# A change to a kernel

A Trainium2 kernel in raw Bass. Each change is traced through the code before it is run; then its result is given, and at the end why.

## The inputs

The reference program's inputs, by name, type and shape:

~~~text
x: float32 [4, 1024, 256]
ctx_1024: float32 [4, 77, 256]
fside_Bx16xSxS2_0: float32 [4, 16, 1024, 77]
L0_xattn_Wq: float32 [256, 256]
L0_xattn_bq: float32 [256]
L0_xattn_Wk: float32 [256, 256]
L0_xattn_bk: float32 [256]
L0_xattn_Wv: float32 [256, 256]
L0_xattn_bv: float32 [256]
L0_xattn_W1: float32 [256, 256]
L0_xattn_b1: float32 [256]
L0_xattn_W2: float32 [256, 256]
L0_xattn_b2: float32 [256]
L0_xattn_W3: float32 [256, 256]
L0_xattn_b3: float32 [256]
L0_xattn_gamma: float32 [1]
L1_xattn_wq: float32 [256, 1024]
L1_xattn_bq: float32 [1024]
L1_xattn_wk: float32 [256, 1024]
L1_xattn_bk: float32 [1024]
L1_xattn_wv: float32 [256, 1024]
L1_xattn_bv: float32 [1024]
L1_xattn_wo: float32 [1024, 256]
L1_xattn_bo: float32 [256]
L1_xattn_ln_g: float32 [256]
L1_xattn_ln_b: float32 [256]
~~~

## The kernel

This version passes the check below. Parts that the changes do not touch are left out, as marked.

~~~python
from contextlib import ExitStack
import concourse.bass as bass
from concourse import mybir
F32 = mybir.dt.float32
F32R = mybir.dt.float32r
ALU = mybir.AluOpType
ACT = mybir.ActivationFunctionType
AX = mybir.AxisListType
P = 128
NB, SEQ, D = 4, 1024, 256
KEYS, HEADS, DK = 77, 16, 64
DC = D // P
TILES = SEQ // P
GROUP = 4
GROUPS = TILES // GROUP
PAIRS = HEADS // 2
HK = HEADS * KEYS
HKP = -(-HK // P) * P
CH = HKP // P
PW = 2 * KEYS
AK = NB * KEYS
BANK = 512
SCORE_PAIRS = [(0, 3), (3, 6), (6, 8)]
SCORE_COLS = [(a * PW, b * PW) for a, b in SCORE_PAIRS]
PT_FILLS = [(0, 4), (4, 8), (8, 10)]
PT_BANK = [0, 1, 0]
HALVES = [(0, HEADS // 2), (HEADS // 2, HEADS)]
SLOTS = 4
YSLOTS = 4
VSTRIDE = P + PW
VWIDTH = P + PAIRS * VSTRIDE
SCALE = DK ** -0.5
EPS = 1e-6
VO_FILLS = CH // 2
VO_IN_STEP = [range(0, 3), range(3, VO_FILLS)]
assert SCALE == 0.125 and CH == PT_FILLS[-1][1]
C_BK0, C_BV0, C_BQ0, C_BQ1, C_BK1, C_BV1 = 0, 2, 4, 6, 14, 22
NCOLS = 30
R_BV0, R_B1, R_B2, R_B3, R_LNG, R_LNB = range(6)
def build(nc, x, xT, cT, fside, wq0, wk0T, wv0T, w1T, w2T, w3T, wqT, wk, wv, wo, cols, rows, bo, gamma, ident_in, out):
    x_v = x.rearrange("(b g i p) d -> p b g i d", b=NB, g=GROUPS, i=GROUP)
    xT_v = xT.rearrange("(c p) n -> p c n", p=P)
    f_v = fside.rearrange("(t p) n -> p t n", p=P)
    out_v = out.rearrange("(t p) n -> p t n", p=P)
    with ExitStack() as ctx:
        def sb(name, shape, dt=F32):
            return ctx.enter_context(nc.sbuf_tensor(name, shape, dt))
        def sem(name):
            return ctx.enter_context(nc.semaphore(name))
# ... lines 50 to 56 left out
        vvs_hi = sb("vvs_hi", [P, NB * BANK], F32R)
        vvs_lo = sb("vvs_lo", [P, NB * BANK], F32R)
        ln_gb = sb("ln_gb", [P, 2, D])
        ident = sb("ident", [P, P])
# ... lines 61 to 75 left out
        x1T_hi = sb("x1T_hi", [P, TILES, D], F32R)
        x1T_lo = sb("x1T_lo", [P, TILES, D], F32R)
        xrow = sb("xrow", [P, TILES * D])
        xT_sb = sb("xT_sb", [P, DC, SEQ])
        attn = sb("attn", [P, TILES * P])
        aT_hi = sb("aT_hi", [P, TILES, P], F32R)
        aT_lo = sb("aT_lo", [P, TILES, P], F32R)
        work = sb("work", [P, (YSLOTS + 4) * D])
        y = work[:, 0:YSLOTS * D].rearrange("p (s d) -> p s d", s=YSLOTS)
        th = work[:, YSLOTS * D:(YSLOTS + 2) * D].rearrange("p (s d) -> p s d", s=2)
        o_sb = work[:, (YSLOTS + 2) * D:(YSLOTS + 4) * D].rearrange("p (s d) -> p s d", s=2)
# ... lines 87 to 97 left out
        wv_sb = fs[:, DC * HEADS * DK:2 * DC * HEADS * DK].rearrange("p (c n) -> p c n", c=DC)
        w123 = xrow[:, 0:3 * DC * D].rearrange("p (w n) -> p w n", w=3)
        wsum = attn[:, 0:DC * D]
        wk0_sb = work[:, 0:DC * D].rearrange("p (c n) -> p c n", c=DC)
        wv0_sb = work[:, DC * D:2 * DC * D].rearrange("p (c n) -> p c n", c=DC)
        wq0_sb = work[:, 2 * DC * D:3 * DC * D].rearrange("p (c n) -> p c n", c=DC)
        vvs_raw = work[:, 3 * DC * D:3 * DC * D + BANK]
        kT0 = blk_v[:, 0:DC * AK].rearrange("p (c n) -> p c n", c=DC)
        vT0 = blk_v[:, DC * AK:2 * DC * AK].rearrange("p (c n) -> p c n", c=DC)
        cT_sb = rb1[:, 0:DC * AK].rearrange("p (c n) -> p c n", c=DC)
        bias_rows = blk_k[:, 0:4 * D].rearrange("p (r d) -> p r d", r=4)
        bq0_rep = rb1[:, DC * AK:DC * AK + DC * P].rearrange("p (c n) -> p c n", c=DC)
        ps = [ctx.enter_context(nc.psum_tensor(f"bank{i}", [P, BANK], F32)) for i in range(8)]
        S_BANK, T_BANK, O_BANK, E_BANK, X_BANK = ps[0:3], ps[3:5], ps[5], ps[6], ps[7]
        L0_BANK = [E_BANK, X_BANK]
        X1T_BANK = [O_BANK, T_BANK[1]]
        ld_ctx, ld_w0, ld_wkv, ld_w123, ld_vec, ld_w1 = (sem(f"ld_{n}") for n in ("ctx", "w0", "wkv", "w123", "vec", "w1"))
        f_loaded = [sem(f"f_loaded{i}") for i in range(SLOTS)]
        xT_loaded = sem("xT_loaded")
        x_loaded = [sem(f"x_loaded{g}") for g in range(GROUPS)]
        out_stored = [sem(f"out_stored{i}") for i in range(YSLOTS)]
        consts_set, wsum_ready, su_filled, su_act, su_dve = (sem(n) for n in ("consts_set", "wsum_ready", "su_filled", "su_act", "su_dve"))
        vvs_step, pads_set = sem("vvs_step"), sem("pads_set")
        vvs_chain, pool_chain = sem("vvs_chain"), sem("pool_chain")
        energy_filled, g_filled, rb_filled, attnT_filled = (sem(n) for n in ("energy_filled", "g_filled", "rb_filled", "attnT_filled"))
        l0_filled, x1T_filled, vo_filled = (sem(n) for n in ("l0_filled", "x1T_filled", "vo_filled"))
        scores_filled, pT_filled, out_filled = (sem(n) for n in ("scores_filled", "pT_filled", "out_filled"))
        blk_k_ready, g_hi_ready, exp0_done, aT_hi_ready = (sem(n) for n in ("blk_k_ready", "g_hi_ready", "exp0_done", "aT_hi_ready"))
        tanh_ready, x1T_hi_ready, vo_hi_ready, pT_hi_ready, exp_done = (sem(n) for n in ("tanh_ready", "x1T_hi_ready", "vo_hi_ready", "pT_hi_ready", "exp_done"))
        blk_v_ready, e_biased, negmax0_ready, rsum0_ready, g_lo_ready = (sem(n) for n in ("blk_v_ready", "e_biased", "negmax0_ready", "rsum0_ready", "g_lo_ready"))
        rb1_ready, aT_lo_ready, gated, x1T_lo_ready, vo_lo_ready = (sem(n) for n in ("rb1_ready", "aT_lo_ready", "gated", "x1T_lo_ready", "vo_lo_ready"))
        s_biased, negmax_ready, rsum_ready, pT_lo_ready = (sem(n) for n in ("s_biased", "negmax_ready", "rsum_ready", "pT_lo_ready"))
        y_summed, y_stats, y_meanvar, var_ready, y_normed = (sem(n) for n in ("y_summed", "y_stats", "y_meanvar", "var_ready", "y_normed"))
        attn_ready, x1_ready, f_biased, probs_ready = (sem(n) for n in ("attn_ready", "x1_ready", "f_biased", "probs_ready"))
        rstd_ready, y_scaled, y_final = (sem(n) for n in ("rstd_ready", "y_scaled", "y_final"))
        def f_slot(s, a=0, b=HK):
            return fs[:, (s % SLOTS) * HKP + a:(s % SLOTS) * HKP + b]
        SETUP = ([("kT0", i, "act") for i in range(DC)] + [("vT0", i, "dve") for i in range(DC)]
                 + [kv for j in range(PAIRS) for kv in (("kh", j, "act"), ("vh", j, "dve"))]
                 + [("m", i, "act") for i in range(DC)] + [("rb0", 0, "dve")] + [("vvs", b, "dve") for b in range(NB)])
        N_SETUP = len(SETUP)
        N_PADS_EARLY, N_PADS = 5, 9
        HEAD_WEIGHTS_USED = 2 * DC + 2 * PAIRS
        def evacuated(i):
            who = SETUP[i][2]
            return (su_act if who == "act" else su_dve), sum(w == who for _, _, w in SETUP[:i + 1])
        block = ctx.enter_context(nc.Block())
        @block.sync
        def _(sp):
            def load_xT(b):
                sp.dma_start(xT_sb[:, :, :], xT_v[:, :, bass.ds(b * SEQ, SEQ)]).then_inc(xT_loaded, 16)
            def load_x(b, g):
                sp.dma_start(xrow[:, g * GROUP * D:(g + 1) * GROUP * D].rearrange("p (i d) -> p i d", i=GROUP),
                             x_v[:, bass.ds(b, 1), g, :, :].rearrange("p b i d -> p (b i) d")).then_inc(x_loaded[g], 16)
            def load_f(b, s):
                sp.dma_start(f_slot(s), f_v[:, bass.ds(b * TILES + s, 1), :].rearrange("p t n -> p (t n)")).then_inc(f_loaded[s % SLOTS], 16)
            def store(b, s):
                sp.wait_ge(y_final, b * TILES + s + 1)
                sp.dma_start(out_v[:, bass.ds(b * TILES + s, 1), :].rearrange("p t n -> p (t n)"),
                             y[:, s % YSLOTS, :]).then_inc(out_stored[s % YSLOTS], 16)
            def batch(b, first, last):
                if not first:
                    store(b - 1, 5)
                    store(b - 1, 6)
                    sp.wait_ge(y_summed, b * TILES)
                    load_x(b, 1)
                    store(b - 1, 7)
                for s in range(TILES):
                    if s >= 2:
                        sp.wait_ge(pT_filled, 3 * (b * TILES + s - 1))
                        if s + 2 < TILES:
                            load_f(b, s + 2)
                        elif not last:
                            load_f(b + 1, s + 2 - TILES)
                    elif s + 2 < TILES:
                        if not first:
                            sp.wait_ge(pT_filled, 3 * (b * TILES + s - 1))
                        load_f(b, s + 2)
                    if s == 0 and not last:
                        sp.wait_ge(energy_filled, GROUPS * (b + 1))
                        load_xT(b + 1)
                    if s >= 3:
                        store(b, s - 3)
                    if s == 6 and not last:
                        sp.wait_ge(y_summed, b * TILES + 4)
                        load_x(b + 1, 0)
# ... lines 184 to 209 left out
        def _(pe):
            mm = nc.tensor.matmul
            def three_pass(dst, a_hi, a_lo, b_hi, b_lo, start, stop):
                mm(dst, a_hi, b_hi, start=start, stop=False)
                mm(dst, a_hi, b_lo, start=False, stop=False)
                return mm(dst, a_lo, b_hi, start=False, stop=stop)
            def setup():
                pe.wait_ge(ld_ctx, 16)
                pe.wait_ge(ld_w0, 48)
                for i, (what, n, _) in enumerate(SETUP):
# ... lines 220 to 231 left out
                    for c in range(DC):
# ... lines 233 to 237 left out
                        elif what == "kh":
                            ins = mm(dst[:, 0:AK], wk_sb[:, c, n * P:(n + 1) * P], cT_sb[:, c, :], start=first, stop=last)
                        elif what == "vh":
                            ins = mm(dst[:, 0:AK], wv_sb[:, c, n * P:(n + 1) * P], cT_sb[:, c, :], start=first, stop=last)
                        elif what == "m":
                            ins = mm(dst[:, 0:AK], wq0_sb[:, c, n * P:(n + 1) * P], kT0[:, c, :], start=first, stop=last)
                        elif what == "rb0":
                            ins = mm(dst[:, 0:AK], bq0_rep[:, c, :], kT0[:, c, :], start=first, stop=last)
                        elif what == "vvs":
                            ins = mm(dst[0:KEYS, 0:D], cT_sb[:, c, n * KEYS:(n + 1) * KEYS], wv0_sb[:, c, :], start=first, stop=last)
                    if what == "vvs":
                        for c in range(DC):
                            ins = mm(dst[0:KEYS, D:2 * D], vT0[:, c, n * KEYS:(n + 1) * KEYS], wsum[:, c * D:(c + 1) * D],
                                     start=c == 0, stop=c == DC - 1)
                    ins.then_inc(su_filled, 1)
            def energy(b, g, prev):
                if prev:
                    pe.wait_ge(gated, b * TILES - 1 + g)
                for i in range(GROUP):
                    for c in range(DC):
                        ins = mm(L0_BANK[g][:, i * P:(i + 1) * P], xT_sb[:, c, (g * GROUP + i) * P:(g * GROUP + i + 1) * P],
                                 m_all[:, c, bass.ds(b * KEYS, P)], start=c == 0, stop=c == DC - 1)
                ins.then_inc(energy_filled, 1)
            def g_fill(b, n, prev):
                c, k = n // 3, n % 3
                if c == 0 and prev:
                    pe.wait_ge(s_biased, 3 * b * TILES - 2 + k)
                elif c:
                    pe.wait_ge(g_lo_ready, b * 6 + n - 2)
                a, e = SCORE_PAIRS[k]
                for pr in range(a, e):
                    ins = mm(S_BANK[k][:, (pr - a) * PW:(pr - a + 1) * PW], wqT_sb[:, pr, c * P:(c + 1) * P],
                             blk_k[:, pr * PW:(pr + 1) * PW], start=True, stop=True)
                ins.then_inc(g_filled, 1)
            def rb_fill(b, k):
                pe.wait_ge(g_lo_ready, b * 6 + 4 + k)
                a, e = SCORE_PAIRS[k]
                for pr in range(a, e):
                    ins = mm(S_BANK[k][:, (pr - a) * PW:(pr - a + 1) * PW], bq_rep[:, pr, :],
                             blk_k[:, pr * PW:(pr + 1) * PW], start=True, stop=True)
                ins.then_inc(rb_filled, 1)
            def attnT(b, g):
                pe.wait_ge(e_biased, b * GROUPS + g + 1)
                pe.wait_ge(attn_ready, b * GROUPS + g + 1)
                for i in range(GROUP):
                    ins = nc.tensor.transpose(L0_BANK[g][:, i * P:(i + 1) * P], attn[:, (g * GROUP + i) * P:(g * GROUP + i + 1) * P], ident[:, :])
                ins.then_inc(attnT_filled, 1)
            def l0_out(b, i):
                if i < 2:
                    pe.wait_ge(aT_lo_ready, b * GROUPS + i + 1)
                else:
                    pe.wait_ge(gated, b * TILES + i - 1)
                v = bass.ds(b * BANK, BANK)
                three_pass(L0_BANK[i % 2][:, :], aT_hi[:, i, :], aT_lo[:, i, :], vvs_hi[:, v], vvs_lo[:, v], True, True).then_inc(l0_filled, 1)
            def x1T(b, i, prev):
                pe.wait_ge(x1_ready, b * TILES + i + 1)
                if i >= 2:
                    pe.wait_ge(x1T_lo_ready, b * TILES + i - 1)
                elif prev and i == 0:
                    pe.wait_ge(y_summed, b * TILES)
                elif prev:
                    pe.wait_ge(pT_lo_ready, 3 * b * TILES - 1)
                for c in range(DC):
                    ins = nc.tensor.transpose(X1T_BANK[i % 2][:, c * P:(c + 1) * P], xrow[:, i * D + c * P:i * D + (c + 1) * P], ident[:, :])
                ins.then_inc(x1T_filled, 1)
            def vo_fill(b, n, prev):
                if n == 0:
                    pe.wait_ge(blk_v_ready, b + 1)
                    if prev:
                        pe.wait_ge(pT_lo_ready, 3 * b * TILES)
                elif n == 1:
                    pe.wait_ge(x1T_lo_ready, (b + 1) * TILES)
                else:
                    pe.wait_ge(vo_lo_ready, b * VO_FILLS + n - 1)
                for half in range(2):
                    c = 2 * n + half
                    dst = T_BANK[n % 2][:, half * D:(half + 1) * D]
                    pairs = [pr for pr in range(PAIRS) if pr * PW < (c + 1) * P and (pr + 1) * PW > c * P]
                    for pr in pairs:
                        at = P + pr * VSTRIDE + c * P - pr * PW
                        ins = mm(dst, blk_v[:, at:at + P], wo_sb[:, pr, :], start=pr == pairs[0], stop=c > 0 and pr == pairs[-1])
                    if c == 0:
                        ins = mm(dst, sel_h0[:, :], bo_sb[:, :], start=False, stop=True)
                ins.then_inc(vo_filled, 1)
            def scores(b, s, k, first_tile_of_batch):
                if k == 0:
                    pe.wait_ge(x1T_lo_ready, b * TILES + s + 1)
                if first_tile_of_batch:
                    pe.wait_ge(rb1_ready, 3 * b + k + 1)
                    if k == 0:
                        pe.wait_ge(g_lo_ready, (b + 1) * 6)
                else:
                    pe.wait_ge(s_biased, 3 * (b * TILES + s) - 2 + k)
                a, e = SCORE_COLS[k]
                for c in range(DC):
                    ins = three_pass(S_BANK[k][:, 0:e - a], x1T_hi[:, s, c * P:(c + 1) * P], x1T_lo[:, s, c * P:(c + 1) * P],
                                     g_hi[:, c, a:e], g_lo[:, c, a:e], c == 0, c == DC - 1)
                ins.then_inc(scores_filled, 1)
            def pT(b, s, k):
                at = 3 * (b * TILES + s)
                if k < 2:
                    pe.wait_ge(probs_ready, 2 * (b * TILES + s) + k + 1)
                if k == 2:
                    pe.wait_ge(pT_lo_ready, at + 1)
                elif s == 0 and k == 0:
                    pe.wait_ge(vo_lo_ready, (b + 1) * VO_FILLS)
                elif s > 0:
                    pe.wait_ge(pT_lo_ready, at - (0 if k == 0 else 1))
                c0, c1 = PT_FILLS[k]
                for c in range(c0, c1):
# ... lines 348 to 350 left out
            def pv(b, s, k):
                pe.wait_ge(pT_lo_ready, 3 * (b * TILES + s) + k + 1)
                if k == 0 and s == 0:
                    pe.wait_ge(x1T_lo_ready, (b + 1) * TILES)
                elif k == 0:
                    pe.wait_ge(y_summed, b * TILES + s)
                c0, c1 = PT_FILLS[k]
                for c in range(c0, c1):
                    ins = three_pass(O_BANK[:, 0:D], pt_hi[:, c, :], pt_lo[:, c, :], vo_hi[:, c, :], vo_lo[:, c, :], c == 0, c == CH - 1)
                if k == 2:
                    ins.then_inc(out_filled, 1)
            def head(b, prev, cur):
                if cur:
                    pe.wait_ge(xT_loaded, 16 * (b + 1))
                    energy(b, 0, prev)
                    energy(b, 1, prev)
                if prev:
                    pT(b - 1, 6, 0)
                    pT(b - 1, 6, 1)
                if cur:
                    pe.wait_ge(blk_k_ready, b + 1)
                    for n in range(3):
                        g_fill(b, n, prev)
                if prev:
                    pT(b - 1, 6, 2)
                if cur:
                    for n in range(3, 6):
                        g_fill(b, n, prev)
                if prev:
                    for k in range(3):
                        pv(b - 1, 6, k)
                if cur:
                    attnT(b, 0)
                if prev:
                    pT(b - 1, 7, 0)
                    pT(b - 1, 7, 1)
                if cur:
                    rb_fill(b, 0)
                    rb_fill(b, 1)
                if prev:
                    pT(b - 1, 7, 2)
                if cur:
                    rb_fill(b, 2)
                    attnT(b, 1)
                if prev:
                    for k in range(3):
                        pv(b - 1, 7, k)
                if cur:
                    for i in range(TILES):
                        l0_out(b, i)
                        if i:
                            x1T(b, i - 1, prev)
                    x1T(b, TILES - 1, prev)
            def batch(b, prev):
                head(b, prev, True)
                for s in range(TILES):
                    if s < 2:
                        for k in range(3):
                            scores(b, s, k, s == 0)
                        for n in VO_IN_STEP[s]:
                            vo_fill(b, n, prev)
                        continue
                    pT(b, s - 2, 0)
                    scores(b, s, 0, False)
                    pT(b, s - 2, 1)
                    scores(b, s, 1, False)
                    pT(b, s - 2, 2)
                    pv(b, s - 2, 0)
                    scores(b, s, 2, False)
                    pv(b, s - 2, 1)
                    pv(b, s - 2, 2)
# ... lines 422 to 433 left out
        def _(act):
            copy = nc.scalar.copy
            act.dma_start(ident[:, :], ident_in).then_inc(ld_vec, 16)
            act.dma_start(cols_sb[:, :], cols).then_inc(ld_vec, 16)
            act.dma_start(small[:, 0:1], gamma.partition_broadcast(P)).then_inc(ld_vec, 16)
            act.dma_start(bias_rows, rows[R_BV0:R_B3 + 1, :].partition_broadcast(P)).then_inc(ld_vec, 16)
            act.dma_start(ln_gb[:, :, :], rows[R_LNG:R_LNB + 1, :].partition_broadcast(P)).then_inc(ld_vec, 16)
            act.dma_start(bo_sb[:, :], bo).then_inc(ld_vec, 16)
            def setup():
                act.wait_ge(ld_vec, 96)
                for c in range(DC):
                    ins = copy(bq0_rep[:, c, :], cols_sb[:, C_BQ0 + c:C_BQ0 + c + 1].broadcast_to([P, P]))
                ins.then_inc(consts_set, 1)
                for pr in range(PAIRS):
                    copy(bq_rep[:, pr, :], cols_sb[:, C_BQ1 + pr:C_BQ1 + pr + 1].broadcast_to([P, P]))
                act.wait_ge(pads_set, N_PADS_EARLY)
                for i, (what, n, who) in enumerate(SETUP):
                    src = ps[i % 8][:, 0:AK]
                    if what == "vvs":
                        act.wait_ge(vvs_step, 3 * n + 1)
                        copy(vvs_hi[0:KEYS, n * BANK:(n + 1) * BANK], vvs_raw[0:KEYS, :]).then_inc(vvs_step, 1)
                        continue
                    if who != "act":
                        continue
                    act.wait_ge(su_filled, i + 1)
                    if what == "kT0":
                        ins = nc.scalar.activation(kT0[:, n, :], src, ACT.Identity, bias=cols_sb[:, C_BK0 + n:C_BK0 + n + 1])
                    elif what == "kh":
                        if n == 0:
                            act.wait_ge(wsum_ready, 1)
                        ins = nc.scalar.activation(kh_all[:, n, :], src, ACT.Identity, bias=bk8[:, n:n + 1], scale=SCALE)
                    else:
                        ins = copy(m_all[:, n, 0:AK], src)
                    ins.then_inc(su_act, 1)
            def blk_k_copy(b, prev):
                if prev:
                    act.wait_ge(rb_filled, 3 * b)
                view = blk_k[:, :].rearrange("p (r n) -> p r n", r=PAIRS)
                copy(view[0:DK, :, 0:KEYS], kh_all[0:DK, :, bass.ds(b * KEYS, KEYS)])
                copy(view[DK:P, :, KEYS:PW], kh_all[DK:P, :, bass.ds(b * KEYS, KEYS)]).then_inc(blk_k_ready, 1)
            def g_split(b, n):
                c, k = n // 3, n % 3
                a, e = SCORE_COLS[k]
                act.wait_ge(g_filled, b * 6 + n + 1)
                copy(g_hi[:, c, a:e], S_BANK[k][:, 0:e - a]).then_inc(g_hi_ready, 1)
            def vo_split(b, n):
                act.wait_ge(vo_filled, b * VO_FILLS + n + 1)
                copy(vo_hi[:, 2 * n:2 * n + 2, :].rearrange("p c n -> p (c n)"), T_BANK[n % 2][:, :]).then_inc(vo_hi_ready, 1)
            def exp0(b, g):
                act.wait_ge(negmax0_ready, b * GROUPS + g + 1)
                for i in range(g * GROUP, (g + 1) * GROUP):
                    e = attn[:, i * P:i * P + KEYS]
                    ins = nc.scalar.activation(e, e, ACT.Exp, bias=negmax0[:, i:i + 1], accum_out=sums0[:, i:i + 1])
                ins.then_inc(exp0_done, 1)
            def aT_split(b, g):
                act.wait_ge(attnT_filled, b * GROUPS + g + 1)
                copy(aT_hi[:, g * GROUP:(g + 1) * GROUP, :].rearrange("p i n -> p (i n)"), L0_BANK[g][:, :]).then_inc(aT_hi_ready, 1)
            def tanh(b, i):
                act.wait_ge(l0_filled, b * TILES + i + 1)
                nc.scalar.activation(th[:, i % 2, :], L0_BANK[i % 2][:, D:2 * D], ACT.Tanh, scale=0.5).then_inc(tanh_ready, 1)
            def x1T_split(b, i):
                act.wait_ge(x1T_filled, b * TILES + i + 1)
                copy(x1T_hi[:, i, :], X1T_BANK[i % 2][:, 0:D]).then_inc(x1T_hi_ready, 1)
            def pT_split(b, s, k):
                c0, c1 = PT_FILLS[k]
                act.wait_ge(pT_filled, 3 * (b * TILES + s) + k + 1)
                copy(pt_hi[:, c0:c1, :].rearrange("p c n -> p (c n)"), T_BANK[PT_BANK[k]][:, 0:(c1 - c0) * P]).then_inc(pT_hi_ready, 1)
            def exp(b, s, h0, h1):
                if h0 == 0:
                    act.wait_ge(negmax_ready, b * TILES + s + 1)
                for h in range(h0, h1):
                    e = f_slot(s, h * KEYS, (h + 1) * KEYS)
                    ins = nc.scalar.activation(e, e, ACT.Exp, bias=negmax[:, s % 2, h:h + 1], accum_out=sums[:, s % 2, h:h + 1])
                    if h + 1 in (HALVES[0][1], HALVES[1][1]):
                        ins.then_inc(exp_done, 1)
            def head(b, prev, cur):
                if cur:
                    blk_k_copy(b, prev)
                if prev:
                    pT_split(b - 1, 6, 0)
                    pT_split(b - 1, 6, 1)
                    exp(b - 1, 7, 0, 2)
                if cur:
                    for n in range(3):
                        g_split(b, n)
                if prev:
                    pT_split(b - 1, 6, 2)
                if cur:
                    exp0(b, 0)
                    for n in range(3, 6):
                        g_split(b, n)
                if prev:
                    exp(b - 1, 7, 2, 16)
                if cur:
                    exp0(b, 1)
                    aT_split(b, 0)
                if prev:
                    for k in range(3):
                        pT_split(b - 1, 7, k)
                if cur:
                    aT_split(b, 1)
                    for i in range(TILES):
                        tanh(b, i)
                        if i:
                            x1T_split(b, i - 1)
                    x1T_split(b, TILES - 1)
            def batch(b, prev):
                head(b, prev, True)
                for s in range(TILES):
                    if s == 0:
                        for n in VO_IN_STEP[0]:
                            vo_split(b, n)
                        continue
                    if s == 1:
                        exp(b, 0, 0, HALVES[0][1])
                        for n in VO_IN_STEP[1]:
                            vo_split(b, n)
                        exp(b, 0, HALVES[1][0], HEADS)
                        continue
                    pT_split(b, s - 2, 0)
                    exp(b, s - 1, 0, 2)
                    pT_split(b, s - 2, 1)
                    exp(b, s - 1, 2, 5)
                    pT_split(b, s - 2, 2)
                    exp(b, s - 1, 5, HEADS)
            setup()
            act.wait_ge(su_dve, 2 * DC // 2 + PAIRS)
            act.wait_ge(pads_set, N_PADS)
            batch(0, False)
            with act.Fori(1, NB) as b:
# ... lines 564 to 566 left out
        def _(dve):
            v = nc.vector
            def setup():
# ... lines 570 to 581 left out
                for i, (what, n, who) in enumerate(SETUP):
# ... lines 583 to 592 left out
                    else:
# ... lines 594 to 600 left out
                        v.tensor_tensor(vvs_lo[0:KEYS, n * BANK:(n + 1) * BANK], vvs_raw[0:KEYS, :],
                                        vvs_hi[0:KEYS, n * BANK:(n + 1) * BANK], ALU.subtract).then_inc(vvs_step, 1)
                        continue
                    ins.then_inc(su_dve, 1)
            def blk_v_copy(b, prev):
                if prev:
                    dve.wait_ge(vo_filled, b * VO_FILLS)
                view = blk_v[:, P:].rearrange("p (r n) -> p r n", r=PAIRS)
                v.tensor_copy(view[0:DK, :, 0:KEYS], vh_all[0:DK, :, bass.ds(b * KEYS, KEYS)])
                v.tensor_copy(view[DK:P, :, KEYS:PW], vh_all[DK:P, :, bass.ds(b * KEYS, KEYS)]).then_inc(blk_v_ready, 1)
            def energy(b, g):
                e = attn[:, g * GROUP * P:(g + 1) * GROUP * P].rearrange("p (i n) -> p i n", i=GROUP)[:, :, 0:KEYS]
                dve.wait_ge(energy_filled, b * GROUPS + g + 1)
                v.tensor_tensor(e, L0_BANK[g][:, :].rearrange("p (i n) -> p i n", i=GROUP)[:, :, 0:KEYS],
                                rb0[:, bass.ds(b * KEYS, KEYS)].unsqueeze(1).broadcast_to([P, GROUP, KEYS]), ALU.add).then_inc(e_biased, 1)
                dve.wait_ge(e_biased, b * GROUPS + g + 1)
                v.tensor_reduce(negmax0[:, g * GROUP:(g + 1) * GROUP], e, AX.X, ALU.max, negate=True).then_inc(negmax0_ready, 1)
            def rsum0_of(b, g):
                dve.wait_ge(exp0_done, b * GROUPS + g + 1)
                v.reciprocal(rsum0[:, g * GROUP:(g + 1) * GROUP], sums0[:, g * GROUP:(g + 1) * GROUP]).then_inc(rsum0_ready, 1)
            def g_split(b, n):
                c, k = n // 3, n % 3
                a, e = SCORE_COLS[k]
                dve.wait_ge(g_hi_ready, b * 6 + n + 1)
                v.tensor_tensor(g_lo[:, c, a:e], S_BANK[k][:, 0:e - a], g_hi[:, c, a:e], ALU.subtract).then_inc(g_lo_ready, 1)
            def rb_copy(b, k, prev):
                a, e = SCORE_COLS[k]
                if k == 0 and prev:
                    dve.wait_ge(f_biased, b * TILES)
                dve.wait_ge(rb_filled, 3 * b + k + 1)
                v.tensor_scalar(rb1[:, a:e], S_BANK[k][:, 0:e - a], 0.5, None, ALU.mult).then_inc(rb1_ready, 1)
            def aT_split(b, g):
                dve.wait_ge(aT_hi_ready, b * GROUPS + g + 1)
                sl = slice(g * GROUP, (g + 1) * GROUP)
                v.tensor_tensor(aT_lo[:, sl, :].rearrange("p i n -> p (i n)"), L0_BANK[g][:, :],
                                aT_hi[:, sl, :].rearrange("p i n -> p (i n)"), ALU.subtract).then_inc(aT_lo_ready, 1)
            def gate(b, i, prev):
                dve.wait_ge(tanh_ready, b * TILES + i + 1)
                if i >= 2 or prev:
                    dve.wait_ge(x1_ready, b * TILES + i - 1)
                v.scalar_tensor_tensor(out=o_sb[:, i % 2, :], in0=th[:, i % 2, :], scalar=1.0, in1=L0_BANK[i % 2][:, 0:D],
                                       op0=ALU.add, op1=ALU.mult).then_inc(gated, 1)
            def x1T_split(b, i):
                dve.wait_ge(x1T_hi_ready, b * TILES + i + 1)
                v.tensor_tensor(x1T_lo[:, i, :], X1T_BANK[i % 2][:, 0:D], x1T_hi[:, i, :], ALU.subtract).then_inc(x1T_lo_ready, 1)
            def vo_split(b, n):
                dve.wait_ge(vo_hi_ready, b * VO_FILLS + n + 1)
                v.tensor_tensor(vo_lo[:, 2 * n:2 * n + 2, :].rearrange("p c n -> p (c n)"), T_BANK[n % 2][:, :],
                                vo_hi[:, 2 * n:2 * n + 2, :].rearrange("p c n -> p (c n)"), ALU.subtract).then_inc(vo_lo_ready, 1)
            def s_bias(b, s, k):
                a, e = SCORE_COLS[k]
                if k == 0:
                    dve.wait_ge(f_biased, b * TILES + s + 1)
                dve.wait_ge(scores_filled, 3 * (b * TILES + s) + k + 1)
                v.scalar_tensor_tensor(out=f_slot(s, a, e), in0=f_slot(s, a, e), scalar=2.0, in1=S_BANK[k][:, 0:e - a],
                                       op0=ALU.mult, op1=ALU.add).then_inc(s_biased, 1)
            def s_max(b, s):
                dve.wait_ge(s_biased, 3 * (b * TILES + s + 1))
                v.tensor_reduce(negmax[:, s % 2, :], f_slot(s).rearrange("p (h n) -> p h n", h=HEADS), AX.X, ALU.max,
                                negate=True).then_inc(negmax_ready, 1)
            def recip(b, s, half):
                h0, h1 = HALVES[half]
                dve.wait_ge(exp_done, 2 * (b * TILES + s) + half + 1)
                v.reciprocal(rsum[:, s % 2, h0:h1], sums[:, s % 2, h0:h1]).then_inc(rsum_ready, 1)
            def pT_split(b, s, k):
                c0, c1 = PT_FILLS[k]
                dve.wait_ge(pT_hi_ready, 3 * (b * TILES + s) + k + 1)
                v.tensor_tensor(pt_lo[:, c0:c1, :].rearrange("p c n -> p (c n)"), T_BANK[PT_BANK[k]][:, 0:(c1 - c0) * P],
                                pt_hi[:, c0:c1, :].rearrange("p c n -> p (c n)"), ALU.subtract).then_inc(pT_lo_ready, 1)
            def ln_stats(b, s, may_be_first):
                t = b * TILES + s
                if not (may_be_first and s < YSLOTS):
                    dve.wait_ge(out_stored[s % YSLOTS], 16 * (TILES // YSLOTS) * b + 16 * (s // YSLOTS))
                dve.wait_ge(out_filled, t + 1)
                yt = y[:, s % YSLOTS, :]
                v.tensor_tensor(yt, O_BANK[:, 0:D], xrow[:, s * D:(s + 1) * D], ALU.add).then_inc(y_summed, 1)
                dve.wait_ge(y_summed, t + 1)
                v.bn_stats(stats[:, :], yt).then_inc(y_stats, 1)
                dve.wait_ge(ld_vec, 96)
                dve.wait_ge(y_stats, t + 1)
                v.bn_aggr(meanvar[:, s % YSLOTS, :], stats[:, :]).then_inc(y_meanvar, 1)
                dve.wait_ge(y_meanvar, t + 1)
                v.tensor_scalar(var_eps[:, s % YSLOTS:s % YSLOTS + 1], meanvar[:, s % YSLOTS, 1:2], EPS, None, ALU.add).then_inc(var_ready, 1)
            def ln_norm(b, s):
                yt = y[:, s % YSLOTS, :]
                dve.wait_ge(rstd_ready, b * TILES + s + 1)
                v.tensor_scalar(yt, yt, meanvar[:, s % YSLOTS, 0:1], rstd[:, s % YSLOTS:s % YSLOTS + 1],
                                ALU.subtract, ALU.mult).then_inc(y_normed, 1)
            def head(b, prev, cur):
                if cur:
                    blk_v_copy(b, prev)
                    energy(b, 0)
                    energy(b, 1)
                if prev:
                    pT_split(b - 1, 6, 0)
                    pT_split(b - 1, 6, 1)
                    ln_norm(b - 1, 5)
                if cur:
                    for n in range(3):
                        g_split(b, n)
                if prev:
                    pT_split(b - 1, 6, 2)
                if cur:
                    rsum0_of(b, 0)
                    for n in range(3, 6):
                        g_split(b, n)
                if prev:
                    recip(b - 1, 7, 0)
                    ln_stats(b - 1, 6, False)
                    recip(b - 1, 7, 1)
                if cur:
                    rsum0_of(b, 1)
                    aT_split(b, 0)
                if prev:
                    ln_norm(b - 1, 6)
                    pT_split(b - 1, 7, 0)
                    pT_split(b - 1, 7, 1)
                if cur:
                    rb_copy(b, 0, prev)
                    rb_copy(b, 1, prev)
                if prev:
                    pT_split(b - 1, 7, 2)
                if cur:
                    rb_copy(b, 2, prev)
                    aT_split(b, 1)
                if prev:
                    ln_stats(b - 1, 7, False)
                if cur:
                    for i in range(TILES):
                        gate(b, i, prev)
                        if i:
                            x1T_split(b, i - 1)
                        if i == 1 and prev:
                            ln_norm(b - 1, 7)
                    x1T_split(b, TILES - 1)
                elif prev:
                    ln_norm(b - 1, 7)
            def batch(b, prev):
                head(b, prev, True)
                for s in range(TILES):
                    if s < 2:
                        for k in range(3):
                            s_bias(b, s, k)
                        s_max(b, s)
                        if s:
                            recip(b, 0, 0)
                        for n in VO_IN_STEP[s]:
                            vo_split(b, n)
                        if s:
                            recip(b, 0, 1)
                        continue
                    pT_split(b, s - 2, 0)
                    s_bias(b, s, 0)
                    pT_split(b, s - 2, 1)
                    if s > 2:
                        ln_norm(b, s - 3)
                    s_bias(b, s, 1)
                    pT_split(b, s - 2, 2)
                    recip(b, s - 1, 0)
                    s_bias(b, s, 2)
                    s_max(b, s)
                    recip(b, s - 1, 1)
                    ln_stats(b, s - 2, not prev)
# ... lines 764 to 772 left out
        def _(pool):
            g_ = nc.gpsimd
            def f_bias(b, s):
                pool.wait_ge(f_loaded[s % SLOTS], 16 * ((TILES // SLOTS) * b + s // SLOTS + 1))
                if s == 0:
                    pool.wait_ge(rb1_ready, 3 * (b + 1))
                g_.tensor_tensor(f_slot(s), f_slot(s), rb1[:, :], ALU.add).then_inc(f_biased, 1)
            def normalise(b, s, half):
                h0, h1 = HALVES[half]
                pool.wait_ge(rsum_ready, 2 * (b * TILES + s) + half + 1)
                p = f_slot(s, h0 * KEYS, h1 * KEYS).rearrange("p (h n) -> p h n", n=KEYS)
                g_.tensor_tensor(p, p, rsum[:, s % 2, h0:h1].unsqueeze(2).broadcast_to([P, h1 - h0, KEYS]), ALU.mult).then_inc(probs_ready, 1)
            def normalise0(b, g):
                pool.wait_ge(rsum0_ready, b * GROUPS + g + 1)
                e = attn[:, g * GROUP * P:(g + 1) * GROUP * P].rearrange("p (i n) -> p i n", i=GROUP)[:, :, 0:KEYS]
                g_.tensor_tensor(e, e, rsum0[:, g * GROUP:(g + 1) * GROUP].unsqueeze(2).broadcast_to([P, GROUP, KEYS]),
                                 ALU.mult).then_inc(attn_ready, 1)
            def x1(b, i):
                if i % GROUP == 0:
                    pool.wait_ge(x_loaded[i // GROUP], 16 * (b + 1))
                pool.wait_ge(gated, b * TILES + i + 1)
                xt = xrow[:, i * D:(i + 1) * D]
                g_.tensor_tensor(xt, xt, o_sb[:, i % 2, :], ALU.add).then_inc(x1_ready, 1)
            def rstd_of(b, s):
                pool.wait_ge(var_ready, b * TILES + s + 1)
                j = s % YSLOTS
                g_.tensor_tensor(rstd[:, j:j + 1], var_eps[:, j:j + 1], small[:, 1:2], ALU.pow).then_inc(rstd_ready, 1)
            def ln_affine(b, s):
                yt = y[:, s % YSLOTS, :]
                pool.wait_ge(y_normed, b * TILES + s + 1)
                g_.tensor_tensor(yt, yt, ln_gb[:, 0, :], ALU.mult).then_inc(y_scaled, 1)
                pool.wait_ge(y_scaled, b * TILES + s + 1)
                g_.tensor_tensor(yt, yt, ln_gb[:, 1, :], ALU.add).then_inc(y_final, 1)
            def head(b, prev, cur):
                if prev:
                    rstd_of(b - 1, 5)
                    ln_affine(b - 1, 5)
                if cur:
                    normalise0(b, 0)
                if prev:
                    normalise(b - 1, 7, 0)
                    rstd_of(b - 1, 6)
                    normalise(b - 1, 7, 1)
                if cur:
                    normalise0(b, 1)
                if prev:
                    ln_affine(b - 1, 6)
                    rstd_of(b - 1, 7)
                if cur:
                    for i in range(TILES):
                        x1(b, i)
                        if i == 1 and prev:
                            ln_affine(b - 1, 7)
                        if i == 3:
                            f_bias(b, 0)
                else:
                    ln_affine(b - 1, 7)
            def batch(b, prev):
                head(b, prev, True)
                for s in range(TILES):
                    if s > 2:
                        rstd_of(b, s - 3)
                    if s + 1 < TILES:
                        f_bias(b, s + 1)
                    if s > 2:
                        ln_affine(b, s - 3)
                    if s:
                        normalise(b, s - 1, 0)
                        normalise(b, s - 1, 1)
# ... lines 842 to 844 left out
            g_.memset(sel_h0[:, 0:KEYS], 1.0).then_inc(pads_set, 1)
            g_.memset(vvs_hi[:, :].bitcast(F32), 0.0).then_inc(pads_set, 1)
            g_.memset(vvs_lo[:, :].bitcast(F32), 0.0).then_inc(pads_set, 1)
            g_.memset(m_all[:, :, AK:], 0.0).then_inc(pads_set, 1)
            pool.wait_ge(su_filled, HEAD_WEIGHTS_USED)
# ... lines 850 to 859 left out
_OUT = (NB, SEQ, D)
def kernel(**inputs):
# ... lines 862 to 881 left out
    args = [nc.dram_tensor(k, v.shape, mybir.dt.from_np(v.dtype), kind="ExternalInput").ap() for k, v in arrays.items()]
    args.append(nc.dram_tensor("out_0", (NB * SEQ, D), F32, kind="ExternalOutput").ap())
# ... lines 884 to 887 left out
~~~

## The check

Each version is built for the chip and then run in the instruction-level simulator with its race detector on. The run must end, and the outputs must be finite and agree with the reference within bounds. A version can fail by a data race, a semaphore race, a deadlock, NaN or inf, wrong values, a read of memory that it has not written, or a refusal by the build. The simulator fills memory that was never written with NaN and refuses most reads of bytes that still belong to an earlier tile.

## Change 1, to the kernel above

~~~diff
--- before.py
+++ after.py
@@ -32,6 +32,7 @@
 SCALE = DK ** -0.5
 EPS = 1e-6
 VO_FILLS = CH // 2
+X1T_LAG = 2
 VO_IN_STEP = [range(0, 3), range(3, VO_FILLS)]
 assert SCALE == 0.125 and CH == PT_FILLS[-1][1]
 C_BK0, C_BV0, C_BQ0, C_BQ1, C_BK1, C_BV1 = 0, 2, 4, 6, 14, 22
@@ -110,7 +111,9 @@
         ps = [ctx.enter_context(nc.psum_tensor(f"bank{i}", [P, BANK], F32)) for i in range(8)]
         S_BANK, T_BANK, O_BANK, E_BANK, X_BANK = ps[0:3], ps[3:5], ps[5], ps[6], ps[7]
         L0_BANK = [E_BANK, X_BANK]
-        X1T_BANK = [O_BANK, T_BANK[1]]
+        GATE_BANK = [E_BANK, X_BANK, S_BANK[1], S_BANK[2]]
+        X1T_BANK = [O_BANK, T_BANK[1], S_BANK[0]]
+        NG, NX = len(GATE_BANK), len(X1T_BANK)
         ld_ctx, ld_w0, ld_wkv, ld_w123, ld_vec, ld_w1 = (sem(f"ld_{n}") for n in ("ctx", "w0", "wkv", "w123", "vec", "w1"))
         f_loaded = [sem(f"f_loaded{i}") for i in range(SLOTS)]
         xT_loaded = sem("xT_loaded")
@@ -252,7 +255,7 @@
                     ins.then_inc(su_filled, 1)
             def energy(b, g, prev):
                 if prev:
-                    pe.wait_ge(gated, b * TILES - 1 + g)
+                    pe.wait_ge(gated, b * TILES - NG + 1 + g)
                 for i in range(GROUP):
                     for c in range(DC):
                         ins = mm(L0_BANK[g][:, i * P:(i + 1) * P], xT_sb[:, c, (g * GROUP + i) * P:(g * GROUP + i + 1) * P],
@@ -283,22 +286,28 @@
                     ins = nc.tensor.transpose(L0_BANK[g][:, i * P:(i + 1) * P], attn[:, (g * GROUP + i) * P:(g * GROUP + i + 1) * P], ident[:, :])
                 ins.then_inc(attnT_filled, 1)
             def l0_out(b, i):
-                if i < 2:
-                    pe.wait_ge(aT_lo_ready, b * GROUPS + i + 1)
-                else:
-                    pe.wait_ge(gated, b * TILES + i - 1)
+                if i % GROUP == 0:
+                    pe.wait_ge(aT_lo_ready, b * GROUPS + i // GROUP + 1)
+                if i == 1:
+                    pe.wait_ge(aT_lo_ready, b * GROUPS + 2)
+                elif i in (2, 3):
+                    pe.wait_ge(rb1_ready, 3 * b + i)
+                elif i >= NG:
+                    pe.wait_ge(gated, b * TILES + i - NG + 1)
                 v = bass.ds(b * BANK, BANK)
-                three_pass(L0_BANK[i % 2][:, :], aT_hi[:, i, :], aT_lo[:, i, :], vvs_hi[:, v], vvs_lo[:, v], True, True).then_inc(l0_filled, 1)
+                three_pass(GATE_BANK[i % NG][:, :], aT_hi[:, i, :], aT_lo[:, i, :], vvs_hi[:, v], vvs_lo[:, v], True, True).then_inc(l0_filled, 1)
             def x1T(b, i, prev):
                 pe.wait_ge(x1_ready, b * TILES + i + 1)
-                if i >= 2:
-                    pe.wait_ge(x1T_lo_ready, b * TILES + i - 1)
+                if i >= NX:
+                    pe.wait_ge(x1T_lo_ready, b * TILES + i - NX + 1)
+                elif i == 2:
+                    pe.wait_ge(rb1_ready, 3 * b + 1)
                 elif prev and i == 0:
                     pe.wait_ge(y_summed, b * TILES)
                 elif prev:
                     pe.wait_ge(pT_lo_ready, 3 * b * TILES - 1)
                 for c in range(DC):
-                    ins = nc.tensor.transpose(X1T_BANK[i % 2][:, c * P:(c + 1) * P], xrow[:, i * D + c * P:i * D + (c + 1) * P], ident[:, :])
+                    ins = nc.tensor.transpose(X1T_BANK[i % NX][:, c * P:(c + 1) * P], xrow[:, i * D + c * P:i * D + (c + 1) * P], ident[:, :])
                 ins.then_inc(x1T_filled, 1)
             def vo_fill(b, n, prev):
                 if n == 0:
@@ -323,9 +332,11 @@
                 if k == 0:
                     pe.wait_ge(x1T_lo_ready, b * TILES + s + 1)
                 if first_tile_of_batch:
-                    pe.wait_ge(rb1_ready, 3 * b + k + 1)
                     if k == 0:
                         pe.wait_ge(g_lo_ready, (b + 1) * 6)
+                        pe.wait_ge(x1T_lo_ready, (b + 1) * TILES)
+                    else:
+                        pe.wait_ge(gated, (b + 1) * TILES)
                 else:
                     pe.wait_ge(s_biased, 3 * (b * TILES + s) - 2 + k)
                 a, e = SCORE_COLS[k]
@@ -396,11 +407,11 @@
                     for k in range(3):
                         pv(b - 1, 7, k)
                 if cur:
-                    for i in range(TILES):
-                        l0_out(b, i)
-                        if i:
-                            x1T(b, i - 1, prev)
-                    x1T(b, TILES - 1, prev)
+                    for i in range(TILES + X1T_LAG):
+                        if i < TILES:
+                            l0_out(b, i)
+                        if i >= X1T_LAG:
+                            x1T(b, i - X1T_LAG, prev)
             def batch(b, prev):
                 head(b, prev, True)
                 for s in range(TILES):
@@ -490,10 +501,12 @@
                 copy(aT_hi[:, g * GROUP:(g + 1) * GROUP, :].rearrange("p i n -> p (i n)"), L0_BANK[g][:, :]).then_inc(aT_hi_ready, 1)
             def tanh(b, i):
                 act.wait_ge(l0_filled, b * TILES + i + 1)
-                nc.scalar.activation(th[:, i % 2, :], L0_BANK[i % 2][:, D:2 * D], ACT.Tanh, scale=0.5).then_inc(tanh_ready, 1)
+                if i >= 2:
+                    act.wait_ge(gated, b * TILES + i - 1)
+                nc.scalar.activation(th[:, i % 2, :], GATE_BANK[i % NG][:, D:2 * D], ACT.Tanh, scale=0.5).then_inc(tanh_ready, 1)
             def x1T_split(b, i):
                 act.wait_ge(x1T_filled, b * TILES + i + 1)
-                copy(x1T_hi[:, i, :], X1T_BANK[i % 2][:, 0:D]).then_inc(x1T_hi_ready, 1)
+                copy(x1T_hi[:, i, :], X1T_BANK[i % NX][:, 0:D]).then_inc(x1T_hi_ready, 1)
             def pT_split(b, s, k):
                 c0, c1 = PT_FILLS[k]
                 act.wait_ge(pT_filled, 3 * (b * TILES + s) + k + 1)
@@ -510,33 +523,34 @@
                 if cur:
                     blk_k_copy(b, prev)
                 if prev:
+                    exp(b - 1, 7, 0, 7)
                     pT_split(b - 1, 6, 0)
                     pT_split(b - 1, 6, 1)
-                    exp(b - 1, 7, 0, 2)
                 if cur:
                     for n in range(3):
                         g_split(b, n)
                 if prev:
                     pT_split(b - 1, 6, 2)
-                if cur:
-                    exp0(b, 0)
+                    exp(b - 1, 7, 7, 10)
+                if cur:
                     for n in range(3, 6):
                         g_split(b, n)
-                if prev:
-                    exp(b - 1, 7, 2, 16)
-                if cur:
+                    exp0(b, 0)
+                if prev:
+                    exp(b - 1, 7, 10, 16)
+                if cur:
+                    aT_split(b, 0)
                     exp0(b, 1)
-                    aT_split(b, 0)
                 if prev:
                     for k in range(3):
                         pT_split(b - 1, 7, k)
                 if cur:
                     aT_split(b, 1)
-                    for i in range(TILES):
-                        tanh(b, i)
-                        if i:
-                            x1T_split(b, i - 1)
-                    x1T_split(b, TILES - 1)
+                    for i in range(TILES + X1T_LAG):
+                        if i < TILES:
+                            tanh(b, i)
+                        if i >= X1T_LAG:
+                            x1T_split(b, i - X1T_LAG)
             def batch(b, prev):
                 head(b, prev, True)
                 for s in range(TILES):
@@ -638,11 +652,11 @@
                 dve.wait_ge(tanh_ready, b * TILES + i + 1)
                 if i >= 2 or prev:
                     dve.wait_ge(x1_ready, b * TILES + i - 1)
-                v.scalar_tensor_tensor(out=o_sb[:, i % 2, :], in0=th[:, i % 2, :], scalar=1.0, in1=L0_BANK[i % 2][:, 0:D],
+                v.scalar_tensor_tensor(out=o_sb[:, i % 2, :], in0=th[:, i % 2, :], scalar=1.0, in1=GATE_BANK[i % NG][:, 0:D],
                                        op0=ALU.add, op1=ALU.mult).then_inc(gated, 1)
             def x1T_split(b, i):
                 dve.wait_ge(x1T_hi_ready, b * TILES + i + 1)
-                v.tensor_tensor(x1T_lo[:, i, :], X1T_BANK[i % 2][:, 0:D], x1T_hi[:, i, :], ALU.subtract).then_inc(x1T_lo_ready, 1)
+                v.tensor_tensor(x1T_lo[:, i, :], X1T_BANK[i % NX][:, 0:D], x1T_hi[:, i, :], ALU.subtract).then_inc(x1T_lo_ready, 1)
             def vo_split(b, n):
                 dve.wait_ge(vo_hi_ready, b * VO_FILLS + n + 1)
                 v.tensor_tensor(vo_lo[:, 2 * n:2 * n + 2, :].rearrange("p c n -> p (c n)"), T_BANK[n % 2][:, :],
@@ -700,17 +714,17 @@
                         g_split(b, n)
                 if prev:
                     pT_split(b - 1, 6, 2)
-                if cur:
-                    rsum0_of(b, 0)
+                    recip(b - 1, 7, 0)
+                if cur:
                     for n in range(3, 6):
                         g_split(b, n)
-                if prev:
-                    recip(b - 1, 7, 0)
+                    rsum0_of(b, 0)
+                if prev:
                     ln_stats(b - 1, 6, False)
                     recip(b - 1, 7, 1)
                 if cur:
+                    aT_split(b, 0)
                     rsum0_of(b, 1)
-                    aT_split(b, 0)
                 if prev:
                     ln_norm(b - 1, 6)
                     pT_split(b - 1, 7, 0)
@@ -726,13 +740,13 @@
                 if prev:
                     ln_stats(b - 1, 7, False)
                 if cur:
-                    for i in range(TILES):
-                        gate(b, i, prev)
-                        if i:
-                            x1T_split(b, i - 1)
+                    for i in range(TILES + X1T_LAG):
+                        if i < TILES:
+                            gate(b, i, prev)
+                        if i >= X1T_LAG:
+                            x1T_split(b, i - X1T_LAG)
                         if i == 1 and prev:
                             ln_norm(b - 1, 7)
-                    x1T_split(b, TILES - 1)
                 elif prev:
                     ln_norm(b - 1, 7)
             def batch(b, prev):
@@ -807,10 +821,10 @@
                 if prev:
                     rstd_of(b - 1, 5)
                     ln_affine(b - 1, 5)
+                    normalise(b - 1, 7, 0)
                 if cur:
                     normalise0(b, 0)
                 if prev:
-                    normalise(b - 1, 7, 0)
                     rstd_of(b - 1, 6)
                     normalise(b - 1, 7, 1)
                 if cur:
~~~

### Trace

1. The diff in order.
 - `X1T_LAG = 2` is new. `GATE_BANK` = E, X, S1, S2; `X1T_BANK` = O, T1, S0; NG = 4, NX = 3.
 - PE `energy` gets a new `gated` target.
 - PE `l0_out` writes `GATE_BANK[i % NG]`, with waits on `aT_lo_ready`, `rb1_ready` and `gated`.
 - PE `x1T` writes `X1T_BANK[i % NX]`, with a new `rb1_ready` wait.
 - PE `scores`, first tile: `rb1_ready` is removed; `x1T_lo_ready` and `gated` are added.
 - The loops of PE, ACT and DVE run the x1 transposes two trips late.
 - ACT `tanh` waits on `gated`. In the ACT head, the `exp` of tile 7 is cut at 7, 10 and 16, and `exp0` moves.
 - DVE head: `recip(b - 1, 7, 0)` moves earlier, `rsum0_of` later.
 - Pool head: `normalise(b - 1, 7, 0)` now precedes `normalise0(b, 0)`.

2. Energy. GROUPS = 2 and TILES = 8. For b = 1 the targets are 8 - 4 + 1 + g = 5 and 6. Bank E was last read by gate 4 (count 5), X by gate 5 (count 6). Each gate follows its tanh through `tanh_ready`, so both readers of the bank are covered.

3. `l0_out` by hand, b = 0.
 - i = 0 writes E after `aT_lo_ready` 1; i = 1 writes X after 2.
 - i = 2 writes S1 after `rb1_ready` 2; i = 3 writes S2 after 3. Those counts are `rb_copy` 1 and 2, the last readers of these banks.
 - i = 4 writes E after `aT_lo_ready` 2 and `gated` 1. i = 7 writes S2 after `gated` 4, which is gate 3.
 For b = 3 the bases are 6, 9 and 24, and the offsets hold. Could i = 2 or 3 read an unsplit `aT_lo`? Both lie in group 0, already awaited. Each target is one bank of 512 fp32 columns.

4. `x1T` by hand.
 - i = 0 writes O; with prev, `y_summed` 8b covers `ln_stats(b - 1, 7)`.
 - i = 1 writes T1; `pT_lo_ready` 24b - 1 is fill 1 of tile 7, the last use of T1.
 - i = 2 writes S0 after `rb1_ready` 3b + 1, which is `rb_copy` 0.
 - i = 3 writes O after `x1T_lo_ready` 8b + 1; i = 7 writes T1 after 8b + 5, the split of i = 4.
 ACT and DVE use the same index `i % NX`. DVE waits for `x1T_hi_ready` before reading, so the two readers never meet in a bank.

5. Removed `rb1_ready` in `scores`. S0, k = 0: x1T(2) already waited for `rb_copy` 0 on the same queue, and x1T(5) is the last tenant, covered by `x1T_lo_ready` (b + 1) * 8. S1 and S2: last tenants are l0 6 and 7, read by gates 6 and 7, covered by `gated` (b + 1) * 8. The earlier `rb_copy` 1 and 2 were awaited at l0 2 and 3. The next batch's `g_fill` waits for `s_biased` as before. The Trainium skill's PSUM page wants guards per bank and quadrant, since two engines there at once is an error; every changed tenancy has such a guard.

6. The other banks. `vo_fill` n = 1 takes T1 after `x1T_lo_ready` (b + 1) * 8, and `pv` with s = 0 takes O after the same count. T0 is in neither new list. No tenant remains in them.

7. `th` slots. Previously `l0_out` i waited for gate i - 2, which protected `th[i % 2]`. Now PE may run three banks ahead. Does tanh 2 overwrite `th[0]` before gate 0 has read it? `act.wait_ge(gated, b * TILES + i - 1)` gives 8b + 1 for i = 2, so gate 0 is complete; i = 7 gives 8b + 6, gate 5. For i = 0 and 1 the readers are gates 6 and 7 of the batch before: `scores(b - 1, 0, 1)` waited for all its gates before the chain leading here. `o_sb[i % 2]` keeps its `x1_ready` wait for x1 of i - 2.

8. Lagged loop, a cycle? PE: l0 0, 1, 2, x1T 0, l0 3, x1T 1, l0 4. ACT: tanh 0, 1, 2, split 0, tanh 3. DVE: gate 0, 1, then `ln_norm(b - 1, 7)`, gate 2, split 0, gate 3.
 - tanh 2 needs gate 0, and gate 2 needs x1(0), which needs gate 0. Neither needs a later item.
 - Pool computes `rstd_of(b - 1, 7)` before x1(0), so `ln_norm` after gate 1 proceeds, and `ln_affine` after x1(1) proceeds.
 - Middle trip i = 5: l0 5 needs gate 1. x1T 3 needs x1(3), hence gate 3, tanh 3, l0 3 (all earlier), and DVE split 0, which sits after gate 2.
 - Last trips, i = 8 and 9: only transposes 6 and 7 and their splits remain. x1T 7 needs split 4, issued in trip 6. All three engines emit 8 of each.
 x1(4) needs the load of `xrow` group 1, which SP issues after `y_final` of tile 6 and `y_summed` 8b; both come before the gates.

9. Head order with prev.
 - `exp(b - 1, 7, 0, 7)` waits for `negmax_ready` of tile 7, set in the previous step loop. Heads 7..9 contain h + 1 = 8, and 10..15 contain 16, so `exp_done` still counts twice.
 - DVE `recip(7, 0)` follows pT_split(6, 2), as ACT's second `exp` piece does. PE has filled pT(6, 2) after g_fill 0..2, whose splits precede on both engines.
 - g splits 3..5 follow on both engines. `exp0(0)` then feeds `rsum0_of(0)`.
 - Pool: normalise(7, 0), then normalise0(0), then rstd 6, then normalise(7, 1). The DVE producers come in that order: recip(7, 0), rsum0_of(0), ln_stats 6, recip(7, 1).
 - PE attnT(0) needs normalise0(0) and comes after pv(6). ACT then DVE split it; ACT `exp0(1)` and DVE `rsum0_of(1)` follow, and Pool normalise0(1) is free.
 - PE pT(7, 0) and pT(7, 1) need both normalises, supplied before. pT(7, 2) needs DVE pT_split(7, 0), which needs `ln_norm(6)` (Pool rstd 6, already issued) and ACT's split after exp0(1). No cycle.

10. First and last heads. With b = 0, ACT runs g splits, exp0(0), aT_split 0, exp0(1), aT_split 1, and DVE matches; Pool supplies normalise0(0) before PE attnT(0). In the tail, Pool takes normalise(7, 0), rstd 6, normalise(7, 1), and DVE takes recip(7, 0), ln_stats 6, recip(7, 1): consistent.

11. Earlier `recip(7, 0)` writes `rsum[:, 1]`, last read by Pool normalise of tile 5. DVE has passed pT_split(6, 0), whose chain runs from `probs_ready` of tile 6, a count that includes tile 5. `exp` into `sums[:, 1]` waits for `negmax_ready` 7, after DVE's recips of tile 5. The vector skill page warns that DVE queue order does not secure a read after a write; the moved operations keep their semaphore waits (`exp_done`, `exp0_done`, `aT_hi_ready`), so that warning is met.

12. Legality. ACT and DVE read fp32 PSUM, `scalar_tensor_tensor` has one PSUM input, and Pool touches none. No SBUF is added. The changed tenants' first writes after `setup` go to E and X as before, to banks that g_fill and rb_fill have already used (S), or to O and T1 as before. Parts of kernel and setup are left out; the changed lines do not depend on them.

13. Weighing: no fault was found. The riskiest new access is tanh overwriting `th` while PE runs ahead, closed by the added `gated` wait; next is `scores` on S1 and S2, closed by `gated` (b + 1) * TILES. The forecast is a pass.

Verdict before the run: it passes the check (chance of passing: 93 in 100).

### Result

The version passed the check.

## Why change 1 passed

A near version failed with a data race:

~~~text
RaceCondition: Single-core race (core 0)
WRITE(work) without proper synchronization with prior op READ(work) which is DVE instruction #50, but this WRITE is only synchronized with DVE instructions through #49.
Prior Instruction I-2913 : DVE TensorScalarPtr wait:S[tanh_ready]>=1 out=[dt.float32@work_set+1536:[[2048, 128], [1, 256]]] in=[dt.float32@work_set+1024:[[2048, 128], [1, 256]], 1, dt.float32@bank6_set:[[512, 128], [1, 256]]] op0=AluOpType.add reverse0=False op1=AluOpType.mult reverse1=False apply_transpose=False is_tensor_scalar_addr=False is_scalar_tensor_tensor=True is_tensor_tensor_scan=False negate_second_output=False  update:S[gated]++1
[cut]
~~~

From that version to this one:

~~~diff
--- before.py
+++ after.py
@@ -502,4 +502,6 @@
             def tanh(b, i):
                 act.wait_ge(l0_filled, b * TILES + i + 1)
+                if i >= 2:
+                    act.wait_ge(gated, b * TILES + i - 1)
                 nc.scalar.activation(th[:, i % 2, :], GATE_BANK[i % NG][:, D:2 * D], ACT.Tanh, scale=0.5).then_inc(tanh_ready, 1)
             def x1T_split(b, i):
~~~

The likeliest break was the `th` buffer, which still has two slots while `GATE_BANK` has four banks. In the kernel before the change, `l0_out(b, i)` waited for `gated` at `b * TILES + i - 1` for every `i >= 2`. Through `l0_filled`, that also kept `tanh` i off `th[:, i % 2, :]` until gate i - 2 had read it. The new `l0_out` waits for `rb1_ready` at i = 2 and 3, and from i = 4 only for gate i - 4, so that cover is gone.

The added `act.wait_ge(gated, b * TILES + i - 1)` restores it: 1 for i = 2 and 6 for i = 7 in batch 0.

The near version differs only by lacking that wait. Its message names the prior read: the gate with `wait:S[tanh_ready]>=1`, input `work_set+1024` (`th` slot 0, since `YSLOTS * D` = 1024) and bank 6, which is gate 0 of batch 0. The unordered writer is not named; it is likely tanh 2, ordered with DVE only through #49, one instruction before that gate.

The deciding rule comes from the code and the message: a reused slot needs a wait that covers its last reader. The bank handovers are guarded separately, through `rb1_ready`, `gated` and `x1T_lo_ready`.

The trace in hindsight. The forecast was right. Step 7 decided it: it saw that PE may run three banks ahead of two `th` slots, and closed the overwrite of `th[0]` with the added `gated` wait. The near version's race on that same read bears this out. Recounting the targets in steps 2 to 5 and 7 gives the same values, as do the head orders in steps 8 to 10.

Step 12 notes the left-out parts of kernel and setup and rests nothing on them. The pass settles, for the simulator, the deadlock questions of steps 8 to 10 and the bank handovers of steps 2 to 6; a chip was not run.

To carry over. When a producer's bank rotation is deepened and its wait on the consumer is loosened, check every shallower buffer further down that the old wait protected indirectly, and find the wait that now covers its last reader.
